# A change to a kernel

A Trainium2 kernel in raw Bass. Each change is traced through the code before it is run; then its result is given, and at the end why.

## The inputs

From the reference program:

~~~python
kernel_name = 'mk_decoder_postln_d1_seqx_r8_cb0b83'
~~~

The reference program's inputs, by name, type and shape:

~~~text
x: float32 [4, 256, 256]
ctx_1024: float32 [4, 256, 128]
L0_attn_Wq: float32 [2048, 256]
L0_attn_Wk: float32 [2048, 256]
L0_attn_Wv: float32 [2048, 256]
L0_attn_Wa: float32 [2048, 256]
L0_attn_ba: float32 [2048]
L0_attn_Wb: float32 [16, 256]
L0_attn_bb: float32 [16]
L0_attn_Wg: float32 [2048, 256]
L0_attn_Wo: float32 [256, 2048]
L0_attn_qc_w: float32 [2048, 1, 4]
L0_attn_qc_b: float32 [2048]
L0_attn_kc_w: float32 [2048, 1, 4]
L0_attn_kc_b: float32 [2048]
L0_attn_vc_w: float32 [2048, 1, 4]
L0_attn_vc_b: float32 [2048]
L0_attn_ln_g: float32 [128]
L0_attn_ln_b: float32 [128]
L0_xattn_in_proj_w: float32 [256, 128]
L0_xattn_conv_w: float32 [256, 1, 4]
L0_xattn_conv_b: float32 [256]
L0_xattn_x_proj_w: float32 [40, 256]
L0_xattn_dt_proj_w: float32 [256, 8]
L0_xattn_dt_proj_b: float32 [256]
L0_xattn_A_log: float32 [256, 16]
L0_xattn_D: float32 [256]
L0_ffn_w1: float32 [1024, 256]
L0_ffn_w2: float32 [1024, 256]
L0_ffn_w3: float32 [256, 1024]
~~~

## The kernel

This version passes the check below. Parts that the changes do not touch are left out, as marked.

~~~python
from contextlib import ExitStack
import numpy as np
import concourse.bass as bass
from concourse import mybir
ALU = mybir.AluOpType
ACT = mybir.ActivationFunctionType
F32 = mybir.dt.float32
BF16 = mybir.dt.bfloat16
AX = mybir.AxisListType.X
P = 128
B, S, HID = 4, 256, 256
T = B * S
H, D = 16, 128
SCALE = D ** -0.5
HG = 4
G = H // HG
NB = HG * B
KT = HID // P
TAPS = 4
EPS = 1e-5
N8 = S // 8
NV = 3 * TAPS + 4
def flat(ap):
    return ap.rearrange("p s b -> p (s b)") if len(ap.shape) == 3 else ap.rearrange("p k s b -> p k (s b)")
def lowbit(n):
    return n & -n
RING = 6
def plan_attention():
# ... lines 29 to 35 left out
    for n in range(N8):
# ... lines 37 to 48 left out
        for q in range(ng):
# ... lines 50 to 55 left out
            else:
                within[-1].append(None)
    return steps, grams, merges, ahead, within
STEPS, GRAMS, MERGES, AHEAD, WITHIN = plan_attention()
STEP = {s: i for i, s in enumerate(STEPS)}
GRAM = {g: i for i, g in enumerate(GRAMS)}
MERGE = {a: j for j, a in enumerate(MERGES)}
def merge_step(j):
    mid, q = MERGES[j]
    return STEP[(mid, lowbit(mid), q)]
def gram_on_scalar(g):
    return g[0] == "merge" and lowbit(MERGES[g[1]][0]) >= 32
def grams_out(i):
    on_s = sum(gram_on_scalar(g) for g in GRAMS[:i])
    return i - on_s, on_s
RESCALE = []
for _n in range(N8):
    if _n:
        RESCALE.append(8 * _n + 4)
    _mid = 8 * (_n + 1)
    if _mid < S and lowbit(_mid) != _mid:
        RESCALE.append(_mid)
RESCALED = {mid: i + 1 for i, mid in enumerate(RESCALE)}
def free(ap, offset, dims):
    return bass.AP(ap.tensor, ap.offset + offset, [ap.ap[0]] + dims)
def pairs(t, hl):
    return t[:, :, hl * B:hl * B + B].rearrange("p s b -> p b s")
def columns(block, m, q):
    return block.rearrange("p s b -> p (s b)")[:, q::m // 8]
def attention(nc, ctx, d, sb, sem, bank, c):
# ... lines 86 to 88 left out
    vec = sb("vec", [P, HG, NV])
# ... lines 90 to 92 left out
    K = sb("K", [P, S, NB])
    KQ = sb("KQ", [P, 2, S, NB])
    W = sb("W", [P, S, NB])
    A = sb("A", [P, S, NB])
    RP = sb("RP", [P, 2, S, NB])
    V = sb("V", [P, NB * S + 64])
    V4 = sb("V4", [P, 8, NB])
    E = sb("E", [P, 2, 2, 2, 4, 4 * NB])
    C4 = sb("C4", [P, 2, 2, 2, 4 * NB])
    GH = sb("GH", [P, 2, 2, 4, 4, NB])
# ... lines 103 to 106 left out
    gm8 = sb("gm8", [P, 2, 2, 8 * NB])
    gmM = sb("gmM", [P, RING, 256])
    VT = sb("VT", [P, 2, P])
    tot = {m: sb(f"tot{m}", [P, S // m, NB]) for m in (4, 8, 16, 32, 64, 128)}
    tot[2] = RP[:, 0, 0:S // 2, :]
    yacc, cst = c.x1, c.cst
    Vr = V[:, 0:NB * S].rearrange("p (s b) -> p s b", b=NB)
    Kf, Of = (t.rearrange("p s b -> p (s b)") for t in (K[:, :, :], RP[:, 1]))
    RAW = B * (S + TAPS - 1)
    raw = [V[:, i * RAW:(i + 1) * RAW].rearrange("p (b s) -> p b s", b=B) for i in range(2)]
    bet = [V[:, 2 * RAW + i * T:2 * RAW + (i + 1) * T].rearrange("p (b s) -> p b s", b=B)
           for i in range(2)]
    sq = [V[:, i * 512:(i + 1) * 512] for i in range(2)]
    sd = [V[:, 1024 + i * 512:1536 + i * 512] for i in range(2)]
    BD, GM, TR, RR = bank[0:2], bank[2:4], bank[4:6], bank[6:8]
    PJ = [GM[0], GM[1], TR[0], TR[1]]
    bandps = [t[:, :].rearrange("p (k u f) -> p k u f", k=2, u=4) for t in BD]
    s_in = sem("inputs_loaded")
    s_wts = sem("weights_loaded")
    s_arr = sem("engines_arrived")
    s_go = sem("next_group")
    names = ["proj_done", "proj_taken", "conv_done", "silu_done", "decay_ready", "beta_ready",
             "kq_ready", "w_ready", "pads_zero", "gram_done", "gram_vec", "gram_act", "band_done",
             "gh_ready", "decays_ready", "v4_ready", "v_ready", "turn_done", "turned",
             "merge_done", "merged", "rescaled", "o_ready", "mean_done", "centred", "squared",
             "var_done", "ln_ready", "std_ready", "norm_ready", "gate_done", "gate_ready", "y_done", "y_added",
             "dve_step", "pool_step", "affine_ready", "wts_used"]
    q = {n: sem(n) for n in names}
    s_x1 = sem("x1_step")
# ... lines 136 to 139 left out
    def item_of(j):
        if j < 3 * HG * 2:
            return j // 6, (j // 2) % 3, j % 2
        j -= 3 * HG * 2
        return j // 4, 3 + (j // 2) % 2, j % 2
    NJ = 5 * HG * 2
    def sync_prog(sp):
# ... lines 147 to 149 left out
        sp.dma_start(lnv[:, :], d["lnv"]).then_inc(s_in, 16)
        sp.dma_start(cst[:, :], d["cst"]).then_inc(s_in, 16)
        with sp.Fori(0, G) as g:
            sp.dma_start(vec[:, :, :], d["vec"][g]).then_inc(s_wts, 16)
            for hl in range(HG):
                sp.dma_start(wall[:, hl], d["wall"][g, hl]).then_inc(s_wts, 16)
# ... lines 156 to 162 left out
    def group_end(eng, g):
        eng.drain().then_inc(s_arr, 1)
        eng.wait_ge(s_go, g + 1)
    def pe_prog(pe):
# ... lines 167 to 170 left out
        with pe.Fori(0, G) as g:
# ... lines 172 to 186 left out
            pe.wait_ge(q["proj_taken"], NJ)
            pe.wait_ge(q["kq_ready"], HG)
            pe.wait_ge(q["silu_done"], 3 * HG)
            def gram(i):
                kind, at = GRAMS[i]
                if i >= 2:
                    v, s = grams_out(i - 1)
                    if gram_on_scalar(GRAMS[i - 2]):
                        pe.wait_ge(q["gram_act"], s)
                    else:
                        pe.wait_ge(q["gram_vec"], v)
                mid, qi = (8 * at, 0) if kind == "block" else MERGES[at]
                m = 8 if kind == "block" else lowbit(mid)
                tau = mid if kind == "block" else mid - m
                kk = columns(K[:, tau:tau + m, :], m, qi)
                qq = KQ[:, :, mid:mid + m, qi::m // 8]
                out = GM[i % 2][:, 0:256].rearrange("p (k t b) -> p k t b", k=2, t=m)
                pe.matmul(out, kk, qq, start=True, stop=True).then_inc(q["gram_done"], 1)
            def band(n):
                pe.wait_ge(q["gram_vec"], grams_out(GRAM[("block", n)] + 1)[0])
                if n:
                    pe.wait_ge(q["gh_ready"], n)
                for x in range(2):
                    for u in range(4):
                        mm = pe.matmul(bandps[x][:, :, u, NB * u:], sel[:, 4 * x + u, :],
                                       gm8[:, n % 2, :, NB * (4 * x + u):NB * (4 * x + 4)],
                                       start=(u == 0), stop=(u == 3), skip_group_check=True)
                mm.then_inc(q["band_done"], 1)
            def turn(s):
                mid, m, qi = STEPS[s]
                if m == 4:
                    pe.wait_ge(q["v4_ready"], mid // 8 + 1)
                    src = columns(V4[:, :, :], 8, 0)
                else:
                    if qi == 0:
                        pe.wait_ge(q["v_ready"], mid // 8)
                    src = columns(Vr[:, mid - m:mid, :], m, qi)
                if s >= 2:
                    pe.wait_ge(q["turned"], s - 1)
                pe.transpose(TR[s % 2][:, 0:P], src, ident).then_inc(q["turn_done"], 1)
            def merge(s):
# ... lines 228 to 231 left out
                if m == 4:
                    n = mid // 8
                    rhs = gm8[:, n % 2, :, 4 * NB:]
                    out = RR[s % 2][:, 0:8 * NB].rearrange("p (k f) -> p k f", k=2)
                else:
                    j = MERGE[(mid, qi)]
                    v, a_ = grams_out(GRAM[("merge", j)] + 1)
                    if m >= 32:
                        pe.wait_ge(q["gram_act"], a_)
                    else:
                        pe.wait_ge(q["gram_vec"], v)
                    rhs, out = gmM[:, j % RING, :], RR[s % 2][:, 0:256]
                pe.matmul(out, VT[:, s % 2, :], rhs, start=True, stop=True)\
                  .then_inc(q["merge_done"], 1)
            gram(0)
            band(0)
            for n in range(N8):
                if n + 1 < N8:
                    gram(GRAM[("block", n + 1)])
                    for j in AHEAD[n][:1]:
                        gram(GRAM[("merge", j)])
                s = STEP[(8 * n + 4, 4, 0)]
# ... lines 254 to 270 left out
            for j in range(2 * HG):
# ... lines 272 to 279 left out
                mm.then_inc(q["gate_done"], 1)
            pe.wait_ge(q["o_ready"], N8)
            def mean(i):
                if i >= 2:
                    pe.wait_ge(q["centred"], i - 1)
                pe.matmul(BD[i % 2][:, :], ones, Of[:, 512 * i:512 * i + 512],
                          start=True, stop=True).then_inc(q["mean_done"], 1)
            def var(i):
                pe.wait_ge(q["squared"], i + 1)
                if i >= 2:
                    pe.wait_ge(q["std_ready"], i - 1)
                pe.matmul(GM[i % 2][:, :], ones, sq[i % 2],
                          start=True, stop=True).then_inc(q["var_done"], 1)
# ... lines 293 to 309 left out
    def act_prog(act):
        act.wait_ge(s_in, 16 * 5)
        act.wait_ge(s_const, 2)
        with act.Fori(0, G) as g:
            act.wait_ge(s_wts, 16 * (HG + 2))
            act.wait_ge(q["pads_zero"], 1)
            def silu(i):
                hl, mat = i // 3, i % 3
                act.wait_ge(q["conv_done"], i + 1)
                dst = conv_dst(hl, mat)
                act.activation(dst, dst, ACT.Silu, bias=vec[:, hl, 3 * TAPS + mat:3 * TAPS + mat + 1])\
                   .then_inc(q["silu_done"], 1)
# ... lines 322 to 336 left out
            for j in range(3 * HG * 2, NJ):
# ... lines 338 to 343 left out
                else:
                    if hl >= 2 and half == 0:
                        act.wait_ge(q["kq_ready"], hl - 1)
                        act.wait_ge(q["w_ready"], hl - 1)
                    act.activation(bet[hl % 2][:, 2 * half:2 * half + 2, :],
                                   PJ[j % 4][:, :].rearrange("p (b s) -> p b s", b=2),
                                   ACT.Sigmoid, bias=c.bbg[:, hl:hl + 1])\
                       .then_inc(q["proj_taken"], 1)
            def gram_out(j):
                m = lowbit(MERGES[j][0])
                nb = P // m
                i = GRAM[("merge", j)]
                act.wait_ge(q["gram_done"], i + 1)
                if j >= RING:
                    act.wait_ge(q["merge_done"], merge_step(j - RING) + 1)
                for b_ in range(nb):
                    src = GM[i % 2][:, 0:256].rearrange("p (f b) -> p f b", b=nb)[:, :, b_]
                    dst = gmM[:, j % RING, :].rearrange("p (f b) -> p f b", b=nb)[:, :, b_]
                    keep = SCALE if m == 128 else cst[:, KEEP[m] + b_:KEEP[m] + b_ + 1]
                    ins = act.activation(dst, src, ACT.Copy, scale=keep)
                ins.then_inc(q["gram_act"], 1)
            def grams_taken(js):
                for j in js:
                    if gram_on_scalar(("merge", j)):
                        gram_out(j)
            def turn_out(s):
                act.wait_ge(q["turn_done"], s + 1)
                if s >= 2:
                    act.wait_ge(q["merge_done"], s - 1)
                act.copy(VT[:, s % 2, :], TR[s % 2][:, 0:P]).then_inc(q["turned"], 1)
            for n in range(N8):
                if n + 1 < N8:
                    grams_taken(AHEAD[n][:1])
                turn_out(STEP[(8 * n + 4, 4, 0)])
                if n + 1 < N8:
                    grams_taken(AHEAD[n][1:])
                    mid = 8 * (n + 1)
                    ng = lowbit(mid) // 8
                    s0 = STEP[(mid, lowbit(mid), 0)]
                    turn_out(s0)
                    for i in range(ng):
                        if i + 1 < ng:
                            turn_out(s0 + i + 1)
                        if WITHIN[n][i] is not None:
                            grams_taken([WITHIN[n][i]])
            for j in range(2 * HG):
                act.wait_ge(q["gate_done"], j + 1)
                act.activation(pairs(K[:, :, :], j // 2)[:, 2 * (j % 2):2 * (j % 2) + 2, :],
                               TR[j % 2][:, :].rearrange("p (b s) -> p b s", b=2), ACT.Sigmoid)\
                   .then_inc(q["gate_ready"], 1)
            for i in range(8):
# ... lines 395 to 400 left out
                if i >= 2:
                    act.wait_ge(q["norm_ready"], i - 1)
                act.activation(sd[i % 2], GM[i % 2][:, :], ACT.Ln, bias=c.eps5).then_inc(q["ln_ready"], 1)
                act.wait_ge(q["ln_ready"], i + 1)
                act.activation(sd[i % 2], sd[i % 2], ACT.Exp, scale=-0.5).then_inc(q["std_ready"], 1)
            group_end(act, g)
    def conv_dst(hl, mat):
        return pairs([KQ[:, 1], K[:, :, :], W[:, :, :]][mat], hl)
    def dve_prog(dve):
        mask8, mask16 = cst[:, 128:384], cst[:, 384:640]
        cnt = [0]
        def step(ins):
            ins.then_inc(q["dve_step"], 1)
            cnt[0] += 1
        def done():
            dve.wait_ge(q["dve_step"], cnt[0])
        for x in range(2):
            dve.memset(BD[x][:, :], 0.0)
        dve.memset(c.ones, 1.0 / P)
        dve.memset(c.eps5, EPS).then_inc(s_const, 1)
        dve.wait_ge(s_in, 16 * 5)
        dve.wait_ge(s_const, 2)
        with dve.Fori(0, G) as g:
# ... lines 424 to 438 left out
            for hl in range(HG):
                dve.wait_ge(q["proj_taken"], 3 * HG * 2 + 4 * hl + 4)
                dve.wait_ge(q["silu_done"], 3 * HG)
                dve.scalar_tensor_tensor(out=pairs(KQ[:, 0], hl), in0=pairs(K[:, :, :], hl),
                                         scalar=-SCALE, in1=bet[hl % 2], op0=ALU.mult, op1=ALU.mult)\
                   .then_inc(q["kq_ready"], 1)
            dve.wait_ge(q["w_ready"], HG)
            def gram_mask(i, mask, dst, dst_free):
                dve.wait_ge(q["gram_done"], i + 1)
                if dst_free is not None:
                    dve.wait_ge(q["merge_done"], dst_free + 1)
                dve.tensor_tensor(dst, GM[i % 2][:, 0:256], mask, ALU.mult).then_inc(q["gram_vec"], 1)
            def mask_merges(js):
                for j in js:
                    if not gram_on_scalar(("merge", j)):
                        gram_mask(GRAM[("merge", j)], mask8 if lowbit(MERGES[j][0]) == 8 else mask16,
                                  gmM[:, j % RING, :], merge_step(j - RING) if j >= RING else None)
            def mask_block(n):
                gram_mask(GRAM[("block", n)], mask8, gm8[:, n % 2].rearrange("p k f -> p (k f)"),
                          STEP[(8 * (n - 2) + 4, 4, 0)] if n >= 2 else None)
            def weigh(n):
                dve.wait_ge(q["band_done"], n + 1)
                dve.wait_ge(q["decays_ready"], n + 1)
                for x in range(2):
                    ins = dve.tensor_tensor(GH[:, :, x].rearrange("p k u t b -> p k (u t b)"),
                                            BD[x][:, :].rearrange("p (k f) -> p k f", k=2),
                                            E[:, n % 2, :, x].rearrange("p k u f -> p k (u f)"),
                                            ALU.mult)
                    if x == 0:
                        step(ins)
                ins.then_inc(q["gh_ready"], 1)
            def solve4(n, x):
                t = 8 * n + 4 * x
                r = n % 2
                if (n, x) != (0, 0):
                    step(dve.tensor_tensor(pend[:, x], flat(RP[:, :, t:t + 4, :]), C4[:, r, :, x], ALU.mult))
                    done()
                    w4 = flat(W[:, t:t + 4, :])
                    step(dve.tensor_tensor(w4, w4, pend[:, x, 0], ALU.add))
                    done()
                else:
                    step(dve.memset(pend[:, x], 0.0))
                for u in range(3):
                    k = 3 - u
                    step(dve.tensor_tensor(tmp[:, 0:k, :], GH[:, 0, x, u, u + 1:4, :],
                                           W[:, t + u:t + u + 1, :].broadcast_to([P, k, NB]), ALU.mult))
                    done()
                    rest = flat(W[:, t + u + 1:t + 4, :])
                    step(dve.tensor_tensor(rest, rest, flat(tmp[:, 0:k, :]), ALU.add))
                    done()
            def to_end(dst, n, x):
                t = 8 * n + 4 * x
                return dve.tensor_tensor(dst, W[:, t:t + 4, :], E[:, n % 2, 1, x, :, 3 * NB:], ALU.mult)
            def outputs(n):
                t = 8 * n
                uu = free(W[:, t:t + 1, :], 0, [[NB, 8], [0, 4], [1, NB]])
                step(dve.tensor_tensor(prod[:, :, :, :],
                                       GH[:, 1].rearrange("p x u t b -> p (x u) t b"), uu, ALU.mult))
                done()
                step(dve.tensor_reduce(red[:, :, :], prod[:, :, :, :].rearrange("p (x u) t b -> p x (t b) u", x=2),
                                       AX, ALU.add))
                done()
                ins = dve.tensor_tensor(RP[:, 1, t:t + 8, :].rearrange("p (x t) b -> p x (t b)", x=2),
                                        red[:, :, :], pend[:, :, 1], ALU.add)
                ins.then_inc(q["o_ready"], 1)
            def take(s):
                mid, m, qi = STEPS[s]
                dve.wait_ge(q["merge_done"], s + 1)
                if m == 4:
                    dst = flat(RP[:, :, mid:mid + 4, :])
                    src = RR[s % 2][:, 0:8 * NB].rearrange("p (k f) -> p k f", k=2)
                else:
                    dst = RP[:, :, mid:mid + m, qi::m // 8]
                    src = RR[s % 2][:, 0:256].rearrange("p (k t b) -> p k t b", k=2, t=m)
                if mid in RESCALED:
                    dve.wait_ge(q["rescaled"], RESCALED[mid])
                    dve.tensor_tensor(dst, dst, src, ALU.add).then_inc(q["merged"], 1)
                else:
                    dve.tensor_copy(dst, src).then_inc(q["merged"], 1)
            mask_block(0)
            weigh(0)
            dve.wait_ge(q["gh_ready"], 1)
            for n in range(N8):
                if n:
                    dve.wait_ge(q["merged"], STEP[(8 * n, lowbit(8 * n), 0)] + lowbit(8 * n) // 8)
                solve4(n, 0)
                if n >= 1:
                    dve.wait_ge(q["merge_done"], STEP[(8 * n - 4, 4, 0)] + 1)
                to_end(V4[:, 0:4, :], n, 0).then_inc(q["v4_ready"], 1)
                if n + 1 < N8:
                    mask_block(n + 1)
                    mask_merges(AHEAD[n][:1])
                s = STEP[(8 * n + 4, 4, 0)]
                take(s)
                dve.wait_ge(q["merged"], s + 1)
                solve4(n, 1)
                mid = 8 * (n + 1)
                if mid < S:
# ... lines 537 to 541 left out
                    while mid % (2 * m) == 0:
                        step(ins)
                        done()
                        reg = Vr[:, mid - 2 * m:mid - m, :]
                        ins = dve.tensor_tensor(reg, reg, tot[m][:, mid // m - 1:mid // m, :]
                                                .broadcast_to([P, m, NB]), ALU.mult)
                        m *= 2
                    ins.then_inc(q["v_ready"], 1)
                    mask_merges(AHEAD[n][1:])
                outputs(n)
                if mid < S:
                    weigh(n + 1)
                    dve.wait_ge(q["gh_ready"], n + 2)
                    for i in range(lowbit(mid) // 8):
                        take(STEP[(mid, lowbit(mid), i)])
            for i in range(8):
                o = Of[:, 512 * i:512 * i + 512]
                dve.wait_ge(q["mean_done"], i + 1)
                dve.tensor_tensor(o, o, BD[i % 2][:, :], ALU.subtract).then_inc(q["centred"], 1)
                if i:
                    norm(dve, i - 1, step, done)
            norm(dve, 7, step, done)
            dve.wait_ge(c.s_tok, 16)
# ... lines 565 to 569 left out
        layernorm(dve, c, s_x1, s_x1s, yacc)
    def norm(dve, i, step, done):
        o = Of[:, 512 * i:512 * i + 512]
        dve.wait_ge(q["std_ready"], i + 1)
        step(dve.tensor_tensor(o, o, sd[i % 2], ALU.mult))
        done()
        step(dve.tensor_scalar(o, o, lnv[:, 0:1], lnv[:, 1:2], ALU.mult, ALU.add))
        done()
        dve.wait_ge(q["gate_ready"], i + 1)
        dve.tensor_tensor(o, o, Kf[:, 512 * i:512 * i + 512], ALU.mult).then_inc(q["norm_ready"], 1)
    def pool_prog(pool):
        cnt = [0]
        def step(ins):
            ins.then_inc(q["pool_step"], 1)
            cnt[0] += 1
            pool.wait_ge(q["pool_step"], cnt[0])
        pool.memset(E[:, :, :, :, :, :], 0.0)
        pool.memset(V4[:, :, :], 0.0)
# ... lines 588 to 596 left out
        with pool.Fori(0, G) as g:
            cnt[0] = 0
            for i in range(2):
                ins = pool.memset(raw[i][:, :, 0:TAPS - 1], 0.0)
            ins.then_inc(q["pads_zero"], 1)
            pool.tensor_copy(c.wbg, wbT[:, :, bass.ds(g * HG, HG)].rearrange("p k h -> p h k"))
            pool.tensor_copy(c.bbg, bb[:, bass.ds(g * HG, HG)]).then_inc(q["wts_used"], 1)
            for hl in range(HG):
                pool.wait_ge(q["proj_taken"], 3 * HG * 2 + 4 * hl + 4)
                pool.wait_ge(q["silu_done"], 3 * HG)
                w = pairs(W[:, :, :], hl)
                pool.tensor_tensor(w, w, bet[hl % 2], ALU.mult).then_inc(q["w_ready"], 1)
            prev = A
            for m in (2, 4, 8, 16, 32, 64, 128):
                step(pool.tensor_tensor(tot[m][:, :, :], prev[:, 0::2, :], prev[:, 1::2, :], ALU.mult))
                prev = tot[m]
            def decays(n):
                if n >= 2:
                    pool.wait_ge(q["v_ready"], n - 1)
                r = n % 2
                e, c4, a = E[:, 0, 0, 0, 0, 0:1], C4[:, 0, 0, 0, 0:1], A[:, 0, 0:1]
                ex, ei, t0 = r * 1024, r * 1024 + 512, 8 * n
                def pair(start, off, k):
                    return free(e, start + off * NB, [[256, 2], [64 + NB, k], [1, NB]])
                def dec(off, k):
                    return free(a, (t0 + off) * NB, [[4 * NB, 2], [NB, k], [1, NB]])
                step(pool.tensor_copy(pair(ei, 1, 3), dec(1, 3)))
                step(pool.tensor_copy(pair(ex, 2, 2), dec(1, 2)))
                step(pool.tensor_tensor(pair(ei, 2, 2), pair(ei, 1, 2), dec(2, 2), ALU.mult))
                step(pool.tensor_copy(pair(ex, 3, 1), pair(ei, 2, 1)))
                step(pool.tensor_tensor(pair(ei, 3, 1), pair(ei, 2, 1), dec(3, 1), ALU.mult))
                c4i, c4x = r * 256 + 128, r * 256
                step(pool.tensor_tensor(free(c4, c4i, [[64, 2], [NB, 4], [1, NB]]),
                                        free(e, ei, [[256, 2], [NB, 4], [1, NB]]),
                                        free(a, t0 * NB, [[4 * NB, 2], [0, 4], [1, NB]]), ALU.mult))
                pool.tensor_copy(free(c4, c4x + NB, [[64, 2], [1, 3 * NB]]),
                                 free(c4, c4i, [[64, 2], [1, 3 * NB]])).then_inc(q["decays_ready"], 1)
            def rescale(mid):
                m = lowbit(mid)
                par = mid - m
                pool.wait_ge(q["merged"], STEP[(par, lowbit(par), 0)] + max(1, lowbit(par) // 8))
                reg = RP[:, :, mid:mid + m, :]
                t = free(tot[m][:, par // m:par // m + 1, :], 0, [[0, 2], [0, m], [1, NB]])
                ins = pool.tensor_tensor(reg, reg, t, ALU.mult)
                ins.then_inc(q["rescaled"], 1)
            decays(0)
            for n in range(N8):
                if n:
                    rescale(8 * n + 4)
                if n + 1 < N8:
                    decays(n + 1)
                mid = 8 * (n + 1)
                if mid in RESCALED and mid < S:
                    rescale(mid)
            group_end(pool, g)
    s_pm = sem("pool_memsets")
    return sync_prog, pe_prog, act_prog, dve_prog, pool_prog, s_in, s_x1, s_x1s
def layernorm(dve, c, s_step, s_std, y):
    n = 0
    def step(ins):
        nonlocal n
        ins.then_inc(s_step, 1)
        n += 1
        dve.wait_ge(s_step, n)
# ... lines 661 to 673 left out
LN_STEPS = 2 * (T // P)
LN_ALL = LN_STEPS + 1 + T // P
N = 16
DM = 128
R = 8
BC = 2 * N
ET = HID // P
MV = TAPS + 3 + N
FF = 4 * HID
FT = FF // P
NT = T // P
MAGIC = 1.5 * 2.0 ** 23
LOG1P = [1.0 / (2 * k + 1) for k in range(1, 7)]
def mamba(nc, d, sb, sem, bank, c):
# ... lines 688 to 716 left out
    NIN = 5
    def loads(sp):
        sp.dma_start(ctxT[:, :], d["ctxT"]).then_inc(q["m_in"], 16)
        sp.dma_start(winT[:, :], d["winT"]).then_inc(q["m_in"], 16)
        sp.dma_start(xpT[:, :, :], d["xpT"].rearrange("(k p) r -> p k r", p=P)).then_inc(q["m_in"], 16)
        sp.dma_start(dtT[0:R, :], d["dtT"]).then_inc(q["m_in"], 16)
        sp.dma_start(mv[:, :, :], d["mvec"]).then_inc(q["m_in"], 16)
# ... lines 724 to 766 left out
    def act_prog(act):
        act.wait_ge(q["m_in"], 16 * NIN)
        act.wait_ge(q["m_pads"], 1)
        for et in range(ET):
            for half in range(2):
                i = 2 * et + half
                act.wait_ge(q["m_proj"], i + 1)
                ps = bank[i][:, :].rearrange("p (b s) -> p b s", b=2)
                act.copy(raw[:, et, 2 * half:2 * half + 2, TAPS - 1:], ps).then_inc(q["m_taps"], 1)
                act.activation(u[:, et, 2 * half:2 * half + 2, :], ps, ACT.Copy,
                               scale=mv[:, et, TAPS - 1:TAPS]).then_inc(q["m_taps"], 1)
        for et in range(ET):
            act.wait_ge(q["m_conv"], et + 1)
            act.activation(u[:, et], u[:, et], ACT.Silu, bias=mv[:, et, TAPS:TAPS + 1])\
               .then_inc(q["m_u_ready"], 1)
        act.copy(pick[0:3 * BC, :], c.cst[0:3 * BC, PICK:PICK + BC]).then_inc(q["m_bc_raw"], 1)
        act.wait_ge(q["m_xd_done"], 2)
        act.copy(rest[0:3 * BC, :], c.ps[0:3 * BC, 4 * 512:6 * 512]).then_inc(q["m_bc_raw"], 1)
        act.copy(parts[0:3 * BC, :], c.ps[0:3 * BC, 4 * 512:6 * 512]).then_inc(q["m_bc_raw"], 1)
        act.wait_ge(q["m_xd_done"], 4)
        for half in range(2):
            act.copy(xd[0:R, 512 * half:512 * half + 512], bank[6 + half][0:R, :]).then_inc(q["m_xd_ready"], 1)
        for et in range(ET):
            act.wait_ge(q["m_dt_done"], 2 * et + 2)
# ... lines 791 to 811 left out
    def dve_prog(dve):
        cnt = [0]
        def step(ins):
            ins.then_inc(q["m_step"], 1)
            cnt[0] += 1
            dve.wait_ge(q["m_step"], cnt[0])
# ... lines 818 to 826 left out
        for et in range(ET):
            dve.wait_ge(q["m_u_ready"], et + 1)
            dve.tensor_scalar(y[:, et * T:(et + 1) * T], uf[:, et * T:(et + 1) * T],
                              mv[:, et, TAPS + 2:TAPS + 3], None, ALU.mult).then_inc(q["m_hC_free"], 1)
        dve.wait_ge(q["m_bc_raw"], 3)
        step(dve.tensor_tensor(rest[BC:2 * BC, :], rest[BC:2 * BC, :], parts[BC:2 * BC, :], ALU.subtract))
# ... lines 833 to 848 left out
        step(dve.scalar_tensor_tensor(out=e[:, :], in0=e[:, :], scalar=1.0, in1=s[:, :],
                                      op0=ALU.add, op1=ALU.mult))
        dve.wait_ge(q["m_A"], 2 * ET)
        dve.scalar_tensor_tensor(out=dt[:, :], in0=e[:, :], scalar=2.0, in1=dt[:, :],
                                 op0=ALU.mult, op1=ALU.add).then_inc(q["m_dt_ready"], 1)
        dve.tensor_scalar(negA[:, :], negA[:, :], -1.0, None, ALU.mult).then_inc(q["m_dt_ready"], 1)
        dve.wait_ge(q["m_dt_ready"], 2)
        dve.tensor_tensor(du[:, :], dt[:, :], uf, ALU.mult).then_inc(q["m_du"], 1)
# ... lines 857 to 890 left out
    def pool_prog(pool):
        pool.memset(raw[:, :, :, 0:TAPS - 1], 0.0).then_inc(q["m_pads"], 1)
        pool.wait_ge(q["m_hC_free"], 2)
        with pool.Fori(0, ET) as et:
            for n in range(N):
                pool.wait_ge(q["m_hC"], et * N + (n + 1))
                pool.sem_inc(q["m_seen"], 1)
                ys = y[:, bass.ds(et * T, T)]
                pool.tensor_tensor(ys, ys, hC[:, n % 2], ALU.add).then_inc(q["m_acc"], 1)
                pool.wait_ge(q["m_acc"], et * N + (n + 1))
                pool.sem_inc(q["m_hC_free"], 1)
    return loads, pe_prog, act_prog, dve_prog, pool_prog
def ffn(nc, d, sb, sem, bank, c):
# ... lines 904 to 926 left out
    TP = bank[4][:, :].bitcast(BF16)
    def loads(sp):
        sp.dma_start(wf["w1"][:, :].rearrange("p (k f) -> p k f", k=KT),
                     d["w1T"].rearrange("(k p) f -> p k f", p=P)).then_inc(q["w"], 16)
        sp.dma_start(wf["w2"][:, :].rearrange("p (k f) -> p k f", k=KT),
                     d["w2T"].rearrange("(k p) f -> p k f", p=P)).then_inc(q["w"], 16)
        sp.dma_start(wf["w3"][:, :].rearrange("p (k f) -> p k f", k=FT),
                     d["w3T"].rearrange("(k p) f -> p k f", p=P)).then_inc(q["w"], 16)
    def w_act(act):
        act.wait_ge(q["w"], 48)
        for i, k in enumerate(("w1", "w2", "w3")):
            if i:
                act.wait_ge(q["wsum"], i)
            act.activation(junk, wf[k][:, :], ACT.Abs, accum_out=wsum[:, i:i + 1]).then_inc(q["wsum"], 1)
        act.copy(identb[:, :], c.cst[:, 0:P]).then_inc(q["const"], 1)
    def w_pe(pe):
        pe.wait_ge(q["wsum"], 3)
        pe.matmul(bank[0][:, 0:3], c.ones, wsum[:, :], start=True, stop=True).then_inc(q["wmean"], 1)
    def w_dve(dve):
        n = 0
        def step(ins):
            nonlocal n
            ins.then_inc(q["wstep"], 1)
            n += 1
            dve.wait_ge(q["wstep"], n)
# ... lines 952 to 954 left out
        for i, k in enumerate(("w1", "w2", "w3")):
            step(dve.tensor_scalar(wf[k][:, :], wf[k][:, :], wscale[:, i:i + 1], MAGIC, ALU.mult, ALU.add))
            step(dve.tensor_scalar(wf[k][:, :], wf[k][:, :], MAGIC + 1, MAGIC - 1, ALU.min, ALU.max))
            dve.tensor_scalar(wq[k][:, :], wf[k][:, :], MAGIC, None, ALU.subtract).then_inc(q["wq"], 1)
    def root(pool, dst, src, scale, eps, signal):
        pool.tensor_scalar(dst, src, scale, eps, ALU.mult, ALU.add).then_inc(q["pool"], 1)
    def pool_prog(pool):
        n = 0
        pool.memset(col[:, 0:1], -0.5).then_inc(q["const"], 1)
        pool.wait_ge(q["const"], 2)
        pool.wait_ge(q["ssq"], NT)
        pool.tensor_scalar(rr, ssq, 1.0 / HID, 1e-6, ALU.mult, ALU.add).then_inc(q["pool"], 1)
        pool.wait_ge(q["pool"], 1)
        pool.tensor_tensor(rr, rr, col[:, 0:1].broadcast_to([P, NT]), ALU.pow).then_inc(q["rms"], 1)
        with pool.Fori(0, NT) as tb:
            pool.wait_ge(q["hssq"], tb + 1)
            pool.sem_inc(q["seen"], 1)
            pool.tensor_scalar(hr, hss, 1.0 / FF, 1e-6, ALU.mult, ALU.add)\
                .then_inc(q["pool"], 1)
            pool.wait_ge(q["pool"], tb + 2)
            pool.sem_inc(q["seen"], 1)
            pool.tensor_tensor(hr, hr, col[:, 0:1], ALU.pow).then_inc(q["hrms"], 1)
    def quantise(dve, dst, work, src, r, s_, step):
        step(dve.tensor_scalar(work, src, r, s_, ALU.mult, ALU.mult))
        step(dve.tensor_scalar(work, work, MAGIC, MAGIC + 127, ALU.add, ALU.min))
        return dve.tensor_scalar(dst, work, MAGIC - 128, MAGIC, ALU.max, ALU.subtract)
    def dve_prog(dve):
        n = 0
        def step(ins):
            nonlocal n
            ins.then_inc(q["step"], 1)
            n += 1
            dve.wait_ge(q["step"], n)
        x2 = c.x1
        dve.wait_ge(c.s_x2, LN_ALL)
        step(dve.tensor_reduce(amax, x2[:, :, :], AX, ALU.max, apply_absolute_value=True))
        dve.wait_ge(q["rms"], 1)
        step(dve.tensor_tensor(amax, amax, rr, ALU.mult))
        step(dve.tensor_scalar(amax, amax, EPS, 1.0, ALU.max, ALU.mult))
        step(dve.reciprocal(sc, amax))
        step(dve.tensor_scalar(sc, sc, 127.0, None, ALU.mult))
        dve.tensor_scalar(d1, amax, wmean[:, 0:1], 1.0 / 127, ALU.mult, ALU.mult)
        step(dve.tensor_scalar(d2, amax, wmean[:, 1:2], 1.0 / 127, ALU.mult, ALU.mult))
        for tb in range(NT):
            quantise(dve, xq[:, tb, :], xs[:, tb, :], x2[:, tb, :], rr[:, tb:tb + 1], sc[:, tb:tb + 1], step)\
                .then_inc(q["xq"], 1)
        dve.wait_ge(q["xq"], NT)
        dve.sem_inc(q["h_free"], 1)
        dve.sem_inc(q["y_free"], 1)
        def front(tb):
            at = (lambda a: a[:, tb:tb + 1]) if isinstance(tb, int) else (lambda a: a[:, bass.ds(tb, 1)])
            k = [0]
            K_ = 7
            def hstep(ins):
                ins.then_inc(q["hstep"], 1)
                k[0] += 1
                dve.wait_ge(q["hstep"], tb * K_ + k[0])
            dve.wait_ge(q["silu"], tb + 1)
            dve.scalar_tensor_tensor(out=hb[:, :], in0=c.ps[:, 1024:2048], scalar=at(d2), in1=s1[:, :],
                                     op0=ALU.mult, op1=ALU.mult).then_inc(q["hb"], 1)
            dve.wait_ge(q["hb"], tb + 1)
            dve.sem_inc(q["h_free"], 1)
            hstep(dve.tensor_reduce(ham, hb[:, :], AX, ALU.max, apply_absolute_value=True))
            dve.wait_ge(q["hrms"], tb + 1)
            hstep(dve.tensor_scalar(ham, ham, hr, EPS, ALU.mult, ALU.max))
            hstep(dve.reciprocal(col[:, 1:2], ham))
            hstep(dve.tensor_scalar(col[:, 2:3], col[:, 1:2], 127.0, None, ALU.mult))
            hstep(dve.tensor_scalar(at(d3), ham, wmean[:, 2:3], 1.0 / 127, ALU.mult, ALU.mult))
            quantise(dve, hq[:, :], hs[:, :], hb[:, :], hr, col[:, 2:3], hstep).then_inc(q["hq"], 1)
            dve.wait_ge(q["hq"], tb + 1)
            assert k[0] == K_
        def back(tb):
            at = (lambda a: a[:, tb:tb + 1]) if isinstance(tb, int) else (lambda a: a[:, bass.ds(tb, 1)])
            xt = x2[:, :, :].rearrange("p n h -> p (n h)")[:, bass.ds(tb * HID, HID)]
            dve.wait_ge(q["y"], tb + 1)
            dve.scalar_tensor_tensor(out=xt, in0=bank[5][:, 0:HID], scalar=at(d3), in1=xt,
                                     op0=ALU.mult, op1=ALU.add).then_inc(q["x3"], 1)
            dve.wait_ge(q["x3"], tb + 1)
            dve.sem_inc(q["y_free"], 1)
        front(0)
        with dve.Fori(1, NT) as tb:
            front(tb)
            back(tb - 1)
        back(NT - 1)
    def act_prog(act):
# ... lines 1040 to 1045 left out
        for tb in range(NT):
            act.wait_ge(q["turn"], tb + 1)
            src = bank[6 + tb % 2][:, :].bitcast(BF16)[:, 0:KT * P].rearrange("p (k t) -> p k t", k=KT)
            act.copy(xqT[:, :, P * tb:P * tb + P], src).then_inc(q["xqT"], 1)
        def front(tb):
            act.wait_ge(q["h"], tb + 1)
            act.activation(s1[:, :], c.ps[:, 0:1024], ACT.Silu, scale=d1[:, bass.ds(tb, 1)])\
               .then_inc(q["silu"], 1)
            act.wait_ge(q["hb"], tb + 1)
            act.activation(hsq[:, :], hb[:, :], ACT.Square, accum_out=hss)\
               .then_inc(q["hssq"], 1)
            act.wait_ge(q["hturn"], tb + 1)
            act.copy(hqT[:, :], TP).then_inc(q["hqT"], 1)
        act.wait_ge(q["step"], 6)
        with act.Fori(0, NT) as tb:
# ... lines 1061 to 1073 left out
        def up(tb):
            pe.wait_ge(q["h_free"], tb + 1)
            for i, k in enumerate(("w1", "w2")):
                for half in range(2):
                    for kt in range(KT):
                        mm = pe.matmul(bank[2 * i + half][:, :],
                                       xqT[:, :, :].rearrange("p k t -> p (k t)")[:, bass.ds(tb * P + kt * T, P)],
                                       wq[k][:, kt * FF + 512 * half:kt * FF + 512 * half + 512],
                                       start=(kt == 0), stop=(kt == KT - 1))
            mm.then_inc(q["h"], 1)
        def down(tb):
            pe.wait_ge(q["hq"], tb + 1)
            for j in range(FT):
                mm = pe.transpose(TP[:, j * P:j * P + P], hq[:, j * P:j * P + P], identb[:, :])
            mm.then_inc(q["hturn"], 1)
            pe.wait_ge(q["hqT"], tb + 1)
            pe.wait_ge(q["y_free"], tb + 1)
            for j in range(FT):
                mm = pe.matmul(bank[5][:, 0:HID], hqT[:, j * P:j * P + P], wq["w3"][:, j * HID:j * HID + HID],
                               start=(j == 0), stop=(j == FT - 1))
            mm.then_inc(q["y"], 1)
# ... lines 1095 to 1100 left out
KEEP = {32: 640 + 8 * P, 64: 644 + 8 * P}
PICK = 646 + 8 * P
NCST = PICK + BC
class Shared:
    pass
def build(nc, d, out):
    with ExitStack() as ctx:
        def alloc(stack):
            return lambda name, shape, dt=F32: stack.enter_context(nc.sbuf_tensor(name, shape, dt))
        def sem(name):
            return ctx.enter_context(nc.semaphore(name))
        sb = alloc(ctx)
        c = Shared()
        c.ps = ctx.enter_context(nc.psum_tensor("psum", [P, 8 * 512], F32))
        bank = [c.ps[:, 512 * i:512 * i + 512] for i in range(8)]
        c.x1 = sb("x1", [P, T // P, HID])
        c.cst = sb("cst", [P, NCST])
# ... lines 1118 to 1135 left out
        block = ctx.enter_context(nc.Block())
        def root(act, s_step, s_std):
            act.wait_ge(s_step, LN_STEPS)
            act.activation(c.rstd[:, :], c.mv[:, :, 1], ACT.Sqrt, bias=c.eps5).then_inc(s_std, 1)
        @block.sync
        def _(sp):
            sp.dma_start(c.x1[:, :, :], d["x"].rearrange("(n p) h -> p n h", p=P)).then_inc(c.s_tok, 16)
            a_sync(sp)
            m_load(sp)
            f_load(sp)
            sp.wait_ge(s_x3, LN_ALL)
            sp.dma_start(out.rearrange("b s h -> (b s) h").rearrange("(n p) h -> p n h", p=P),
                         c.x1[:, :, :]).then_inc(s_out, 16)
            sp.wait_ge(s_out, 16)
        @block.tensor
        def _(pe):
            a_pe(pe)
            m_pe(pe)
            pe.wait_ge(c.s_x2, 1)
            w_pe(pe)
            f_pe(pe)
        @block.scalar
        def _(act):
            a_act(act)
            root(act, s_x1, s_x1s)
            w_act(act)
            m_act(act)
            root(act, c.s_x2, s_x2s)
            f_act(act)
            root(act, s_x3, s_x3s)
        @block.vector
        def _(dve):
            a_dve(dve)
            m_dve(dve)
            layernorm(dve, c, c.s_x2, s_x2s, c.x1)
            w_dve(dve)
            f_dve(dve)
            layernorm(dve, c, s_x3, s_x3s, c.x1)
        @block.gpsimd
        def _(pool):
            a_pool(pool)
            m_pool(pool)
            f_pool(pool)
def shape_constants():
    p = np.arange(P)
    cst = np.zeros((P, NCST), np.float32)
# ... lines 1182 to 1192 left out
def kernel(**inp):
# ... lines 1194 to 1202 left out
    vec = np.concatenate(vecs, axis=3).transpose(0, 2, 1, 3)
# ... lines 1204 to 1228 left out
    d = {k[3:]: nc.dram_tensor(k, v.shape, _mybir.dt.from_np(v.dtype), kind="ExternalInput").ap()
         for k, v in arrays.items()}
    out = nc.dram_tensor("out", (B, S, HID), F32, kind="ExternalOutput").ap()
# ... lines 1232 to 1235 left out
~~~

## The check

Each version is built for the chip and then run in the instruction-level simulator with its race detector on. The run must end, and the outputs must be finite and agree with the reference within bounds. A version can fail by a data race, a semaphore race, a deadlock, NaN or inf, wrong values, a read of memory that it has not written, or a refusal by the build. The simulator fills memory that was never written with NaN and refuses most reads of bytes that still belong to an earlier tile.

## Change 1, to the kernel above

~~~diff
--- before.py
+++ after.py
@@ -63,11 +63,15 @@
 def merge_step(j):
     mid, q = MERGES[j]
     return STEP[(mid, lowbit(mid), q)]
-def gram_on_scalar(g):
-    return g[0] == "merge" and lowbit(MERGES[g[1]][0]) >= 32
-def grams_out(i):
-    on_s = sum(gram_on_scalar(g) for g in GRAMS[:i])
-    return i - on_s, on_s
+def gram_taker(g):
+    return "vec" if g[0] == "block" else "act"
+def taken_by(i):
+    e = gram_taker(GRAMS[i])
+    return e, sum(gram_taker(g) == e for g in GRAMS[:i + 1])
+def masked_by_pool(j):
+    return lowbit(MERGES[j][0]) <= 16
+def pool_masks(j):
+    return sum(masked_by_pool(i) for i in range(j + 1))
 RESCALE = []
 for _n in range(N8):
     if _n:
@@ -120,13 +124,14 @@
     sd = [V[:, 1024 + i * 512:1536 + i * 512] for i in range(2)]
     BD, GM, TR, RR = bank[0:2], bank[2:4], bank[4:6], bank[6:8]
     PJ = [GM[0], GM[1], TR[0], TR[1]]
+    bands = c.ps[:, 0:2 * 512].rearrange("p (x k u f) -> p x k u f", x=2, k=2, u=4)
     bandps = [t[:, :].rearrange("p (k u f) -> p k u f", k=2, u=4) for t in BD]
     s_in = sem("inputs_loaded")
     s_wts = sem("weights_loaded")
     s_arr = sem("engines_arrived")
     s_go = sem("next_group")
     names = ["proj_done", "proj_taken", "conv_done", "silu_done", "decay_ready", "beta_ready",
-             "kq_ready", "w_ready", "pads_zero", "gram_done", "gram_vec", "gram_act", "band_done",
+             "kq_ready", "w_ready", "pads_zero", "gram_done", "gram_vec", "gram_act", "gram_pool", "band_done",
              "gh_ready", "decays_ready", "v4_ready", "v_ready", "turn_done", "turned",
              "merge_done", "merged", "rescaled", "o_ready", "mean_done", "centred", "squared",
              "var_done", "ln_ready", "std_ready", "norm_ready", "gate_done", "gate_ready", "y_done", "y_added",
@@ -190,11 +195,8 @@
             def gram(i):
                 kind, at = GRAMS[i]
                 if i >= 2:
-                    v, s = grams_out(i - 1)
-                    if gram_on_scalar(GRAMS[i - 2]):
-                        pe.wait_ge(q["gram_act"], s)
-                    else:
-                        pe.wait_ge(q["gram_vec"], v)
+                    e, k = taken_by(i - 2)
+                    pe.wait_ge(q["gram_" + e], k)
                 mid, qi = (8 * at, 0) if kind == "block" else MERGES[at]
                 m = 8 if kind == "block" else lowbit(mid)
                 tau = mid if kind == "block" else mid - m
@@ -203,7 +205,7 @@
                 out = GM[i % 2][:, 0:256].rearrange("p (k t b) -> p k t b", k=2, t=m)
                 pe.matmul(out, kk, qq, start=True, stop=True).then_inc(q["gram_done"], 1)
             def band(n):
-                pe.wait_ge(q["gram_vec"], grams_out(GRAM[("block", n)] + 1)[0])
+                pe.wait_ge(q["gram_vec"], n + 1)
                 if n:
                     pe.wait_ge(q["gh_ready"], n)
                 for x in range(2):
@@ -235,11 +237,10 @@
                     out = RR[s % 2][:, 0:8 * NB].rearrange("p (k f) -> p k f", k=2)
                 else:
                     j = MERGE[(mid, qi)]
-                    v, a_ = grams_out(GRAM[("merge", j)] + 1)
-                    if m >= 32:
-                        pe.wait_ge(q["gram_act"], a_)
+                    if masked_by_pool(j):
+                        pe.wait_ge(q["gram_pool"], pool_masks(j))
                     else:
-                        pe.wait_ge(q["gram_vec"], v)
+                        pe.wait_ge(q["gram_act"], j + 1)
                     rhs, out = gmM[:, j % RING, :], RR[s % 2][:, 0:256]
                 pe.matmul(out, VT[:, s % 2, :], rhs, start=True, stop=True)\
                   .then_inc(q["merge_done"], 1)
@@ -356,16 +357,18 @@
                 act.wait_ge(q["gram_done"], i + 1)
                 if j >= RING:
                     act.wait_ge(q["merge_done"], merge_step(j - RING) + 1)
+                if masked_by_pool(j):
+                    act.copy(gmM[:, j % RING, :], GM[i % 2][:, 0:256]).then_inc(q["gram_act"], 1)
+                    return
                 for b_ in range(nb):
                     src = GM[i % 2][:, 0:256].rearrange("p (f b) -> p f b", b=nb)[:, :, b_]
                     dst = gmM[:, j % RING, :].rearrange("p (f b) -> p f b", b=nb)[:, :, b_]
                     keep = SCALE if m == 128 else cst[:, KEEP[m] + b_:KEEP[m] + b_ + 1]
                     ins = act.activation(dst, src, ACT.Copy, scale=keep)
                 ins.then_inc(q["gram_act"], 1)
-            def grams_taken(js):
+            def grams_out(js):
                 for j in js:
-                    if gram_on_scalar(("merge", j)):
-                        gram_out(j)
+                    gram_out(j)
             def turn_out(s):
                 act.wait_ge(q["turn_done"], s + 1)
                 if s >= 2:
@@ -373,10 +376,10 @@
                 act.copy(VT[:, s % 2, :], TR[s % 2][:, 0:P]).then_inc(q["turned"], 1)
             for n in range(N8):
                 if n + 1 < N8:
-                    grams_taken(AHEAD[n][:1])
+                    grams_out(AHEAD[n][:1])
                 turn_out(STEP[(8 * n + 4, 4, 0)])
                 if n + 1 < N8:
-                    grams_taken(AHEAD[n][1:])
+                    grams_out(AHEAD[n][1:])
                     mid = 8 * (n + 1)
                     ng = lowbit(mid) // 8
                     s0 = STEP[(mid, lowbit(mid), 0)]
@@ -385,7 +388,7 @@
                         if i + 1 < ng:
                             turn_out(s0 + i + 1)
                         if WITHIN[n][i] is not None:
-                            grams_taken([WITHIN[n][i]])
+                            grams_out([WITHIN[n][i]])
             for j in range(2 * HG):
                 act.wait_ge(q["gate_done"], j + 1)
                 act.activation(pairs(K[:, :, :], j // 2)[:, 2 * (j % 2):2 * (j % 2) + 2, :],
@@ -407,7 +410,7 @@
     def conv_dst(hl, mat):
         return pairs([KQ[:, 1], K[:, :, :], W[:, :, :]][mat], hl)
     def dve_prog(dve):
-        mask8, mask16 = cst[:, 128:384], cst[:, 384:640]
+        mask8 = cst[:, 128:384]
         cnt = [0]
         def step(ins):
             ins.then_inc(q["dve_step"], 1)
@@ -443,30 +446,23 @@
                                          scalar=-SCALE, in1=bet[hl % 2], op0=ALU.mult, op1=ALU.mult)\
                    .then_inc(q["kq_ready"], 1)
             dve.wait_ge(q["w_ready"], HG)
-            def gram_mask(i, mask, dst, dst_free):
-                dve.wait_ge(q["gram_done"], i + 1)
-                if dst_free is not None:
-                    dve.wait_ge(q["merge_done"], dst_free + 1)
-                dve.tensor_tensor(dst, GM[i % 2][:, 0:256], mask, ALU.mult).then_inc(q["gram_vec"], 1)
-            def mask_merges(js):
-                for j in js:
-                    if not gram_on_scalar(("merge", j)):
-                        gram_mask(GRAM[("merge", j)], mask8 if lowbit(MERGES[j][0]) == 8 else mask16,
-                                  gmM[:, j % RING, :], merge_step(j - RING) if j >= RING else None)
             def mask_block(n):
-                gram_mask(GRAM[("block", n)], mask8, gm8[:, n % 2].rearrange("p k f -> p (k f)"),
-                          STEP[(8 * (n - 2) + 4, 4, 0)] if n >= 2 else None)
-            def weigh(n):
+                dve.wait_ge(q["gram_done"], GRAM[("block", n)] + 1)
+                if n >= 2:
+                    dve.wait_ge(q["merge_done"], STEP[(8 * (n - 2) + 4, 4, 0)] + 1)
+                dve.tensor_tensor(gm8[:, n % 2].rearrange("p k f -> p (k f)"),
+                                  GM[GRAM[("block", n)] % 2][:, 0:256], mask8, ALU.mult)\
+                   .then_inc(q["gram_vec"], 1)
+            def weigh_keys(n):
                 dve.wait_ge(q["band_done"], n + 1)
                 dve.wait_ge(q["decays_ready"], n + 1)
-                for x in range(2):
-                    ins = dve.tensor_tensor(GH[:, :, x].rearrange("p k u t b -> p k (u t b)"),
-                                            BD[x][:, :].rearrange("p (k f) -> p k f", k=2),
-                                            E[:, n % 2, :, x].rearrange("p k u f -> p k (u f)"),
-                                            ALU.mult)
-                    if x == 0:
-                        step(ins)
-                ins.then_inc(q["gh_ready"], 1)
+                step(dve.tensor_tensor(GH[:, 0].rearrange("p x u t b -> p x u (t b)")[:, :, 0:3, NB:],
+                                       bands[:, :, 0, 0:3, NB:], E[:, n % 2, 0, :, 0:3, NB:], ALU.mult))
+            def weigh_queries(n):
+                dve.tensor_tensor(GH[:, 1].rearrange("p x u t b -> p x (u t b)"),
+                                  bands[:, :, 1].rearrange("p x u f -> p x (u f)"),
+                                  E[:, n % 2, 1].rearrange("p x u f -> p x (u f)"), ALU.mult)\
+                   .then_inc(q["gh_ready"], 1)
             def solve4(n, x):
                 t = 8 * n + 4 * x
                 r = n % 2
@@ -516,8 +512,8 @@
                 else:
                     dve.tensor_copy(dst, src).then_inc(q["merged"], 1)
             mask_block(0)
-            weigh(0)
-            dve.wait_ge(q["gh_ready"], 1)
+            weigh_keys(0)
+            done()
             for n in range(N8):
                 if n:
                     dve.wait_ge(q["merged"], STEP[(8 * n, lowbit(8 * n), 0)] + lowbit(8 * n) // 8)
@@ -527,7 +523,7 @@
                 to_end(V4[:, 0:4, :], n, 0).then_inc(q["v4_ready"], 1)
                 if n + 1 < N8:
                     mask_block(n + 1)
-                    mask_merges(AHEAD[n][:1])
+                weigh_queries(n)
                 s = STEP[(8 * n + 4, 4, 0)]
                 take(s)
                 dve.wait_ge(q["merged"], s + 1)
@@ -547,11 +543,11 @@
                                                 .broadcast_to([P, m, NB]), ALU.mult)
                         m *= 2
                     ins.then_inc(q["v_ready"], 1)
-                    mask_merges(AHEAD[n][1:])
+                dve.wait_ge(q["gh_ready"], n + 1)
                 outputs(n)
                 if mid < S:
-                    weigh(n + 1)
-                    dve.wait_ge(q["gh_ready"], n + 2)
+                    weigh_keys(n + 1)
+                    done()
                     for i in range(lowbit(mid) // 8):
                         take(STEP[(mid, lowbit(mid), i)])
             for i in range(8):
@@ -578,6 +574,7 @@
         dve.wait_ge(q["gate_ready"], i + 1)
         dve.tensor_tensor(o, o, Kf[:, 512 * i:512 * i + 512], ALU.mult).then_inc(q["norm_ready"], 1)
     def pool_prog(pool):
+        mask8, mask16 = cst[:, 128:384], cst[:, 384:640]
         cnt = [0]
         def step(ins):
             ins.then_inc(q["pool_step"], 1)
@@ -639,15 +636,25 @@
                 t = free(tot[m][:, par // m:par // m + 1, :], 0, [[0, 2], [0, m], [1, NB]])
                 ins = pool.tensor_tensor(reg, reg, t, ALU.mult)
                 ins.then_inc(q["rescaled"], 1)
+            def mask_merges(js):
+                for j in js:
+                    if masked_by_pool(j):
+                        pool.wait_ge(q["gram_act"], j + 1)
+                        pool.tensor_tensor(gmM[:, j % RING, :], gmM[:, j % RING, :],
+                                           mask8 if lowbit(MERGES[j][0]) == 8 else mask16, ALU.mult)\
+                            .then_inc(q["gram_pool"], 1)
             decays(0)
             for n in range(N8):
                 if n:
                     rescale(8 * n + 4)
                 if n + 1 < N8:
+                    mask_merges(AHEAD[n][:1])
                     decays(n + 1)
                 mid = 8 * (n + 1)
                 if mid in RESCALED and mid < S:
                     rescale(mid)
+                if n + 1 < N8:
+                    mask_merges(AHEAD[n][1:])
             group_end(pool, g)
     s_pm = sem("pool_memsets")
     return sync_prog, pe_prog, act_prog, dve_prog, pool_prog, s_in, s_x1, s_x1s
~~~

### Trace

1. The diff, in order.
- Module helpers: blocks are taken by "vec", all merges by "act"; `masked_by_pool` holds for m = 8 or 16.
- `bands`: a view of PSUM columns 0:1024, banks 0 and 1 (BD). New semaphore `gram_pool`.
- PE: `gram`, `band` and `merge` get new wait counts.
- ACT: `gram_out` copies small grams raw into `gmM`, and takes every merge.
- DVE: `mask_merges` leaves; `weigh` splits into `weigh_keys` (k = 0) and `weigh_queries` (k = 1), the latter moved into the trip; the `gh_ready` wait moves before `outputs`.
- Pool: masks `gmM` in place, in two places per trip.

2. Shapes. `bands` factors 1024 as x2, k2, u4, f64, and x has stride 512, so x is the bank, as in `bandps`. Keys: `GH[:, 0]` as [2, 4, 64], cut to [2, 3, 48]; `bands[:, :, 0, 0:3, NB:]` is [2, 3, 48]; E is [r, k, x, u, f], so `E[:, n % 2, 0, :, 0:3, NB:]` is [2, 3, 48]. Queries: all three are [2, 256]. At most three free dims follow the partition, the width `prod` uses. One operand of each is PSUM, the other SBUF, which suits VectorE. The Trainium skill's advanced details allow one instruction to read several PSUM banks. Operands are legal.

3. Do the narrowed keys leave a hole? `solve4` reads `GH[:, 0, x, u, u + 1:4, :]` for u = 0, 1, 2, so t is 1..3. The write covers u 0..2 and f from 16, so t 1..3. `outputs` reads only `GH[:, 1]`, written whole. Band positions with t < u are not written by the matmul, but BD was memset to 0, and in later groups holds finite means; E is zero there from `pool.memset(E...)`. No NaN enters.

4. GH ordering. Trip 0: `weigh_keys(0)`, `done()`, then `solve4(0, 0)`. `weigh_queries(0)` increments `gh_ready` to 1, and `dve.wait_ge(q["gh_ready"], n + 1)` asks for 1 before `outputs(0)`. Trip 15: keys for 15 were stepped at the end of trip 14; queries bring `gh_ready` to 16 and outputs asks 16. Trip 31: 32 and 32. Overwriting: `weigh_queries(n)` follows the `done()` on the product of `outputs(n-1)`; `weigh_keys(n+1)` follows the `done()` calls of `solve4(n, 1)`. Closed.

5. Can band(n+1) overwrite BD while queries are pending? `if n: pe.wait_ge(q["gh_ready"], n)` asks n+1 for band(n+1), reached only by `weigh_queries(n)`, after a `done()` on the keys. Can this later signal make a cycle? band(n+1) also waits `gram_vec` n+2, set by `mask_block(n + 1)`, immediately before `weigh_queries(n)`, which has no wait of its own. Thus no new dependency beyond one already present. The last band is read before `o_ready` reaches 32, which gates `mean`.

6. E slot reuse: `decays(n+2)` waits `v_ready` n+1, raised by DVE in trip n after `weigh_queries(n)`, though DVE waits on `gh_ready` only later. Could Pool overwrite E while the queries read it? Between them lie `take(s)` and `solve4(n, 1)` with their own waits. The skill's PSUM page calls VectorE's queue strict FIFO, and its VectorE page says the next op does not start until the pipe empties. The warning there concerns read-after-write through data not yet visible; this is a read finishing before a much later instruction finishes. Closed by queue order.

7. Gram banks. `taken_by(i - 2)` counts takers of the same kind through index i-2, inclusive. For i = 2 with block 0 first, it gives ("vec", 1), set by `mask_block(0)`. Blocks are masked in n order, merges taken by ACT through `AHEAD` and `WITHIN`. Each bank of GM thus has one reader before its next matmul, so no collision. The plan's body is left out; `gram_act >= j + 1` needs merges numbered in gram order, which the printed lines do not contradict.

8. The ring: ACT writes slot j % 6 after `merge_done` of j-6; Pool waits `gram_act` j+1, masks in place, increments `gram_pool`; PE's merge waits `pool_masks(j)`. For the first small merge j = 0: gram_act 1, gram_pool 1, wait 1. For j = 6: ACT waits for merge 0, which itself followed Pool's mask of slot 0, so neither engine collides. Large merges wait `gram_act` j+1, raised on the last of the `nb` activations on ACT's FIFO queue. Each semaphore has one incrementing engine.

9. Pool operands are SBUF only: ACT moved the gram out of PSUM, and GpSimd never names PSUM. Mask bytes come from the `cst` load; Pool's own input wait is in left-out lines, but ACT waits `s_in` at 16 * 5 before any `gram_act`, which Pool waits on. Closed by that chain. The mask is chosen by m = 8 or 16 as before, so the values agree.

10. Does Pool mask everything PE expects? Pool walks `AHEAD` only. Could a small merge sit in `WITHIN`? The former DVE code also walked only `AHEAD` for small ones and ACT's filter skipped them, so a small one there would have hung a version that ran to its end. None exists.

11. Pool cycles. Trip n: `rescale(8n+4)` waits merges of 8n, whose masks Pool issued by trip n-1. The mask of `AHEAD[n][:1]` waits ACT, which waits a gram PE issues at trip start; `decays(n+1)` asks `v_ready` n, from DVE trip n-1. `rescale(mid)` waits an earlier parent; the last masks follow it. No cycle.

12. ACT cycles: `gram_out(AHEAD[n][0])` now precedes `turn_out(8n+4)` for small m too. Its ring wait was formerly met by DVE before `take(s)`, so merge j-6 belongs to mid at most 8n, already issued. For `AHEAD[n][1:]` the wait precedes `turn_out(s0)`; large merges already used this spot, but the ring bound for small ones lies in `plan_attention`, left out. A residual uncertainty.

13. `gram_pool` must be cleared between groups like the others; it joins `names`, from which `q` is built, and the clearing lines are left out.

14. Weighing: no printed line yields a failure. The riskiest access is Pool's in-place mask of `gmM`, closed by `pool.wait_ge(q["gram_act"], j + 1)` and PE's wait on `gram_pool`. A pass is forecast, with a small remaining risk of a cycle through the unseen plan.

Verdict before the run: it passes the check (chance of passing: 84 in 100).

### Result

The version passed the check.

## Why change 1 passed

A near version was refused by the build:

~~~text
ValueError: I-5836 (InstTensorTensor): ins[0], tensor 'psum', is in PSUM, which the Pool engine (nc.gpsimd) cannot read or write, and the compiler refuses it. Issue this instruction on nc.vector or nc.scalar, or give it a tensor in SBUF
  line 1178, in build: @block.gpsimd
  line 1180, in _: a_pool(pool)
  line 648, in pool_prog: mask_merges(AHEAD[n][:1])
  line 640, in mask_merges: pool.tensor_tensor(gmM[:, j % RING, :], GM[i % 2][:, 0:256],
~~~

From that version to this one (the hunks that bear on the fault; 2 others are left out):

~~~diff
--- before.py
+++ after.py
@@ -65,10 +65,12 @@
     return STEP[(mid, lowbit(mid), q)]
 def gram_taker(g):
-    if g[0] == "block":
-        return "vec"
-    return "act" if lowbit(MERGES[g[1]][0]) >= 32 else "pool"
+    return "vec" if g[0] == "block" else "act"
 def taken_by(i):
     e = gram_taker(GRAMS[i])
     return e, sum(gram_taker(g) == e for g in GRAMS[:i + 1])
+def masked_by_pool(j):
+    return lowbit(MERGES[j][0]) <= 16
+def pool_masks(j):
+    return sum(masked_by_pool(i) for i in range(j + 1))
 RESCALE = []
 for _n in range(N8):
@@ -236,6 +238,8 @@
                 else:
                     j = MERGE[(mid, qi)]
-                    e, k = taken_by(GRAM[("merge", j)])
-                    pe.wait_ge(q["gram_" + e], k)
+                    if masked_by_pool(j):
+                        pe.wait_ge(q["gram_pool"], pool_masks(j))
+                    else:
+                        pe.wait_ge(q["gram_act"], j + 1)
                     rhs, out = gmM[:, j % RING, :], RR[s % 2][:, 0:256]
                 pe.matmul(out, VT[:, s % 2, :], rhs, start=True, stop=True)\
@@ -354,4 +358,7 @@
                 if j >= RING:
                     act.wait_ge(q["merge_done"], merge_step(j - RING) + 1)
+                if masked_by_pool(j):
+                    act.copy(gmM[:, j % RING, :], GM[i % 2][:, 0:256]).then_inc(q["gram_act"], 1)
+                    return
                 for b_ in range(nb):
                     src = GM[i % 2][:, 0:256].rearrange("p (f b) -> p f b", b=nb)[:, :, b_]
@@ -360,8 +367,7 @@
                     ins = act.activation(dst, src, ACT.Copy, scale=keep)
                 ins.then_inc(q["gram_act"], 1)
-            def grams_taken(js):
+            def grams_out(js):
                 for j in js:
-                    if gram_taker(("merge", j)) == "act":
-                        gram_out(j)
+                    gram_out(j)
             def turn_out(s):
                 act.wait_ge(q["turn_done"], s + 1)
@@ -633,10 +639,7 @@
             def mask_merges(js):
                 for j in js:
-                    if gram_taker(("merge", j)) == "pool":
-                        i = GRAM[("merge", j)]
-                        pool.wait_ge(q["gram_done"], i + 1)
-                        if j >= RING:
-                            pool.wait_ge(q["merge_done"], merge_step(j - RING) + 1)
-                        pool.tensor_tensor(gmM[:, j % RING, :], GM[i % 2][:, 0:256],
+                    if masked_by_pool(j):
+                        pool.wait_ge(q["gram_act"], j + 1)
+                        pool.tensor_tensor(gmM[:, j % RING, :], gmM[:, j % RING, :],
                                            mask8 if lowbit(MERGES[j][0]) == 8 else mask16, ALU.mult)\
                             .then_inc(q["gram_pool"], 1)
~~~

The easiest place to break is the small merge masks (m = 8 or 16), which move from VectorE to Pool while the gram lies in PSUM bank `GM[i % 2]`. The rule is that the Pool engine cannot read or write PSUM; the build's message and the Trainium skill's PSUM page both state it.

The near version gave these merges to "pool" and called `pool.tensor_tensor(gmM[:, j % RING, :], GM[i % 2][:, 0:256],`. The message names `ins[0], tensor 'psum'` at that call, so the build refused it.

The passing version puts ScalarE in between: `act.copy(gmM[:, j % RING, :], GM[i % 2][:, 0:256]).then_inc(q["gram_act"], 1)`. Pool then names only SBUF: `gmM` in place, times a mask from `cst`.

The extra hop needs its own ordering. Pool waits `gram_act` at j + 1, and PE waits `gram_pool` at `pool_masks(j)` before a small merge. For j = 0 both counts are 1. The bank is released by ACT's copy, since `gram_taker` now says "act" for every merge. The small merges' ring wait moves to ACT, where the large merges already had theirs: at j = 6 ACT waits for merge 0, which had itself waited for Pool's mask of slot 0.

The moved query weighing holds as well: `band(n + 1)` waits `gh_ready` at n + 1, raised only by `weigh_queries(n)`, and `outputs(n)` waits the same count.

The trace in hindsight. The forecast was right. Step 9 decided it: ACT moves the gram out of PSUM, so Pool's operands are in SBUF, the point on which the near version was refused. Steps 7 and 8 close the counts that go with it.

Step 6 cites "the next op does not start until the pipe empties"; the VectorE page adds that a next op that is not held starts earlier. The strict FIFO queue and the `done()` waits of `solve4(n, 1)`, which precede `v_ready`, carry that step.

Step 12 left the ring bound open and step 13 the clearing of `gram_pool`; both rest on left-out lines, as does part of step 7. The pass settles them for the simulator; a chip run is not run.

To carry over. When work on a matmul result moves to Pool, check that no Pool operand lies in PSUM. If another engine copies the result to SBUF first, check that Pool waits for that copy and that the consumer waits for Pool.
